# A change to a kernel

A Trainium2 kernel in Tile. Each change is traced through the code before it is run; then its result is given, and at the end why.

## The inputs

The reference program's inputs, by name, type and shape:

~~~text
L0_attn_x: float32 [8, 256, 128]
L0_attn_in_w: float32 [256, 128]
L0_attn_in_b: float32 [256]
L0_attn_conv_w: float32 [256, 1, 4]
L0_attn_conv_b: float32 [256]
L0_attn_xp_w: float32 [32, 256]
L0_attn_xp_b: float32 [32]
L0_attn_out_w: float32 [128, 16]
L0_attn_out_b: float32 [128]
L0_ffn_w1_w: float32 [512, 128]
L0_ffn_w1_s: float32 [512]
L0_ffn_w2_w: float32 [512, 128]
L0_ffn_w2_s: float32 [512]
L0_ffn_h1_w: float32 [512, 512]
L0_ffn_h1_s: float32 [512]
L0_ffn_h2_w: float32 [512, 512]
L0_ffn_h2_s: float32 [512]
L0_ffn_w3_w: float32 [128, 512]
L0_ffn_w3_s: float32 [128]
L1_attn_wq: float32 [128, 1024]
L1_attn_wk: float32 [128, 1024]
L1_attn_wv: float32 [128, 1024]
L1_attn_wo: float32 [1024, 128]
L1_attn_W1: float32 [16, 64, 64]
L1_attn_b1: float32 [16, 1, 64]
L1_attn_theta: float32 [16, 64, 1]
L1_attn_theta_bias: float32 [16, 1, 1]
L1_attn_alpha: float32 [64]
L1_attn_gamma: float32 [16, 1, 64]
L1_attn_beta: float32 [16, 1, 64]
L1_ffn_gate_w: float32 [8, 128]
L1_ffn_gate_b: float32 [8]
L1_ffn_w1: float32 [8, 128, 512]
L1_ffn_b1: float32 [8, 512]
L1_ffn_w2: float32 [8, 512, 128]
L1_ffn_b2: float32 [8, 128]
L1_ffn_sw1: float32 [128, 512]
L1_ffn_sb1: float32 [512]
L1_ffn_sw2: float32 [512, 128]
L1_ffn_sb2: float32 [128]
~~~

## The kernel

This version passes the check below. Parts that the changes do not touch are left out, as marked.

~~~python
from contextlib import ExitStack
import numpy as np
import concourse.bacc as bacc
import concourse.bass as bass
import concourse.tile as tile
from concourse import mybir
from concourse._compat import with_exitstack
from concourse.bass_utils import run_bass_kernel_spmd
from concourse.masks import make_identity
F32 = mybir.dt.float32
AF = mybir.ActivationFunctionType
ALU = mybir.AluOpType
AX = mybir.AxisListType
P = 128
B, S, D = 8, 256, 128
NS = 16
DI = 256
FF = 512
NX = 3 * NS
H, HD, K = 16, 64, 64
HH = H // 2
NCH = S // K
NBP = B // 2
HC = H * HD
E = 8
NE = E + 1
TB = NBP * P
NT = NCH * NBP
NJ = 2 * B * S // P + E - 1
GJ = 3
NG = NJ // GJ
CAP = B * S + P
NXG = E * CAP + (NJ - 2 * B * S // P) * P
ROW = D + 2
SLOTS = (5, 2, 1, 4, 0, 3)
EARLY, ROUTE = 6, 5
AT_SILU, AT_SILU_1, AT_XP = 7, 10, 11
FFN = ((0, 2), (1, 11), (2, 16), (3, 3), (4, 4))
SHARED = ((4, 3), (5, 4), (14, 4), (15, 2), (16, 3))
ROUTED = ((6, 5), (7, 4), (8, 6), (9, 5), (10, 4), (11, 6), (12, 5), (13, 3), (14, 2))
RESULTS = ((15, 2), (16, 4), (17, 2))
C_EW2, C_EB1, C_EB2 = FF, 2 * FF, 2 * FF + 4
NEW = C_EB2 + D
I32 = mybir.dt.int32
C_INB, C_CW, C_CB = 0, 2, 10
C_W1S, C_W2S, C_H1S, C_H2S = 12, 16, 20, 24
C_ALPHA, C_INVK, C_XPB = 28, 29, 30
NCOL = C_XPB + 1
R_B1, R_BE = 0, HC
R_G, R_TH = 0, HC
@with_exitstack
def tile_two_layers(ctx: ExitStack, tc: tile.TileContext, t: dict, out: bass.AP):
    nc = tc.nc
    const = ctx.enter_context(tc.tile_pool(name="const", bufs=1))
    small = ctx.enter_context(tc.tile_pool(name="small", bufs=2))
    ps1 = ctx.enter_context(tc.tile_pool(name="ps1", bufs=4, space=bass.MemoryType.PSUM))
    ps2 = ctx.enter_context(tc.tile_pool(name="ps2", bufs=2, space=bass.MemoryType.PSUM))
    side = {}
    side_ctx = ExitStack()
    side["ffn"] = side_ctx.enter_context(tc.tile_pool(name="ffn", bufs=1, side="right"))
    def bank(name):
        return ps1.tile([P, 512], F32, tag="bank", name=name)
    def two_banks(name):
        return ps2.tile([P, 2, 512], F32, tag="two", name=name)
    def resident(name, shape):
        return const.tile(shape, F32, tag=name, name=name)
    def resident_i(name, shape):
        return const.tile(shape, I32, tag=name, name=name)
    def load(name, shape, pool=const):
        sb = pool.tile(shape, F32, tag=name, name=name)
        nc.sync.dma_start(out=sb, in_=t[name])
        return sb
# ... lines 73 to 75 left out
    nc.gpsimd.memset(neg_half, -0.5)
    block_ones = resident("block_ones", [P, P])
    nc.gpsimd.memset(block_ones, 0.0)
    nc.gpsimd.memset(block_ones[0:64, 0:64], 1.0)
    nc.gpsimd.memset(block_ones[64:128, 64:128], 1.0)
    earlier = resident("earlier", [P, P])
    nc.gpsimd.memset(earlier, 1.0)
# ... lines 83 to 104 left out
    x1 = [resident(f"x1_{n}", [P, NBP, D]) for n in range(NCH)]
    xnT = [resident(f"xnT_{n}", [P, NBP, P]) for n in range(NCH)]
    xg_dram = tc.dram_tile([NXG, ROW], F32, name="xg_dram")
    y_dram = tc.dram_tile([2 * B * S, D], F32, name="y_dram")
    xp_dram = tc.dram_tile([2, NBP, NX, S], F32, name="xp_dram")
    turn = []
    def transfer(**what):
        ins = nc.gpsimd.indirect_dma_start(**what).ins
        tc.add_manual_dep(
            ins, turn[0].name,
            mybir.DependencyInfo(mybir.DependencyClass.NoSync, mybir.DependencyReason.DATA),
            reason="in turn",
        )
        return ins
    def rsqrt(dst, src, scale, eps, width):
        v = small.tile([P, H], F32, tag="rs_v", name="rs_v")
        nc.gpsimd.tensor_scalar(v[:, :width], src, scale, eps, ALU.mult, ALU.add)
        turn[:] = [nc.gpsimd.tensor_tensor(dst, v[:, :width], neg_half[:, :width], ALU.pow).ins]
    pending = []
    def later(f):
        pending.append(f)
    def flush():
        now, pending[:] = pending[:], []
        for f in now:
            f()
    def flush_all():
        while pending:
            flush()
    def ln_stats(src):
        st = small.tile([P, NBP, 6], F32, tag="ln_st", name="ln_st")
        mv = small.tile([P, NBP, 2], F32, tag="ln_mv", name="ln_mv")
        for i in range(NBP):
            nc.vector.bn_stats(st[:, i, :], src[:, i, :])
        for i in range(NBP):
            nc.vector.bn_aggr(mv[:, i, :], st[:, i, :])
        rstd = small.tile([P, NBP], F32, tag="ln_r", name="ln_r")
        rsqrt(rstd, mv[:, :, 1], 1.0, 1e-5, NBP)
        return mv, rstd
    def ln_apply_T(src, stats, xn, dstT):
        mv, rstd = stats
        pt = bank("ln_pt").rearrange("p (i q) -> p i q", i=NBP)
        for i in range(NBP):
            nc.vector.tensor_scalar(
                xn[:, i, :], src[:, i, :], mv[:, i, 0:1], rstd[:, i : i + 1], ALU.subtract, ALU.mult
            )
            nc.tensor.transpose(pt[:, i, :], xn[:, i, :], ident)
        nc.scalar.copy(dstT, pt)
    ffn = side["ffn"]
    nc.sync.dma_start(out=x1[0], in_=t["x"][0])
# ... lines 154 to 157 left out
    def empty_rows(pool):
        rows = pool.tile([P, ROW], F32, tag="empty", name="empty", bufs=1)
        nc.gpsimd.memset(rows, 0.0)
        nc.gpsimd.memset(rows[:, D : D + 1], float(2 * B * S))
        nc.gpsimd.memset(rows[:, D + 1 : ROW], -1.0)
        return rows
# ... lines 164 to 172 left out
    kc = resident("kc", [P, D])
    gw = resident("gw", [P, E + H])
    ready = []
    def scatter(tt, k, rows):
        ins = transfer(
            out=xg_dram,
            out_offset=bass.IndirectOffsetOnAxis(ap=slot[:, tt, k : k + 1], axis=0),
            in_=rows,
            in_offset=None,
        )
        tc.declare_no_dep(ins, group="scatter", reason="distinct rows")
        tc.add_to_no_dep_group("scatter", ins)
    def ffn_steps(n):
        s = {}
        def first(m):
            if m == 0:
                s["g"] = ffn.tile([P, 4, TB], F32, tag="g", name="g", bufs=2)
            ms = slice(m * P, (m + 1) * P)
            p1 = bank("p1")
            nc.tensor.matmul(p1, lhsT=w1[:, ms], rhs=xnT[n], start=True, stop=True)
            p2 = bank("p2")
            nc.tensor.matmul(p2, lhsT=w2[:, ms], rhs=xnT[n], start=True, stop=True)
            gs = ffn.tile([P, TB], F32, tag="gs", name="gs", bufs=2)
            nc.scalar.activation(gs, p1, AF.Silu, scale=cols[:, C_W1S + m : C_W1S + m + 1])
# ... lines 197 to 201 left out
        def hidden(w, c, src, dst, m):
            if m == 0:
                s[dst] = ffn.tile([P, 4, TB], F32, tag="g", name=dst, bufs=2)
            pm = bank("pm")
            for k in range(4):
                nc.tensor.matmul(
                    pm, lhsT=w[:, k, m * P : (m + 1) * P], rhs=s[src][:, k, :],
                    start=(k == 0), stop=(k == 3),
                )
            nc.scalar.activation(s[dst][:, m, :], pm, AF.Gelu, scale=cols[:, c + m : c + m + 1])
        def mix(half):
            if half == 0:
                s["po"] = bank("po0")
            for bp in (2 * half, 2 * half + 1):
                for k in range(4):
                    nc.tensor.matmul(
                        s["po"][:, bp * D : (bp + 1) * D], lhsT=s["g2"][:, k, bp * P : (bp + 1) * P],
                        rhs=w3[:, k, :], start=(bp == 0 and k == 0), stop=False,
                    )
        def join():
            nc.tensor.matmul(
                s["po"], lhsT=ysp[:, n].rearrange("p x k -> p (x k)"),
                rhs=out_w.rearrange("p b d -> p (b d)"), start=False, stop=True,
            )
            later(residual)
        def last():
            mix(1)
            join()
        def residual():
            nc.vector.tensor_tensor(
                x1[n], x1[n], s["po"].rearrange("p (b d) -> p b d", b=NBP), ALU.add
            )
            s["stats"] = ln_stats(x1[n])
            later(norm)
        def norm():
            s["row"] = const.tile([P, NBP, ROW], F32, tag="xn1", name="xn1")
            s["xn"] = s["row"][:, :, 0:D]
            ln_apply_T(x1[n], s["stats"], s["xn"], xnT[n])
            nc.gpsimd.tensor_copy(s["row"][:, :, D], second[:, mine])
            nc.gpsimd.tensor_tensor(x1[n], x1[n], kc[:, None, :].to_broadcast([P, NBP, D]), ALU.add)
            later(gates)
        def gates():
            s["pg"] = bank("pg")[:, : NBP * (E + H)].rearrange("p (b c) -> p b c", b=NBP)
            for bp in range(NBP):
                nc.tensor.matmul(s["pg"][:, bp, :], lhsT=xnT[n][:, bp, :], rhs=gw, start=True, stop=True)
            later(scores)
        def scores():
            sg = small.tile([P, NBP, E + H], F32, tag="sg", name="sg")
            nc.vector.tensor_tensor(
                sg, s["pg"], gb[:, None, :].to_broadcast([P, NBP, E + H]), ALU.add
            )
            nc.scalar.activation(sg, sg, AF.Sigmoid)
            later(lambda: rates(sg))
        def rates(sg):
            nc.vector.tensor_scalar(eta[:, n], sg[:, :, E : E + H], te, None, ALU.mult)
            s["s"] = sg[:, :, 0:E]
            work = const.tile([P, 7, NBP * E], F32, tag="rt", name="rt")
            s["w"] = [work[:, i, :] for i in range(7)]
            choose(0)
            later(lambda: choose(1))
        def t_e(ap):
            return ap.rearrange("p (t e) -> p t e", e=E)
        def e_t(ap):
            return ap.rearrange("p (e t) -> p e t", e=E)
        mine = slice(n * NBP, (n + 1) * NBP)
        def choose(k):
            shape = [P, NBP, E]
            left = t_e(s["w"][2]) if k else s["s"]
            m = wgt[:, mine, k]
            nc.vector.tensor_reduce(m, left, AX.X, ALU.max)
            eq = t_e(s["w"][k])
            nc.vector.tensor_tensor(eq, left, m.unsqueeze(2).to_broadcast(shape), ALU.is_equal)
            nc.vector.tensor_tensor(eq, eq, rank[:, None, :].to_broadcast(shape), ALU.mult)
            mr = small.tile([P, NBP], F32, tag="tk_mr", name="tk_mr") if k else s["row"][:, :, D + 1]
            nc.vector.tensor_reduce(mr, eq, AX.X, ALU.max)
            nc.vector.tensor_tensor(eq, eq, mr.unsqueeze(2).to_broadcast(shape), ALU.is_equal)
            if k == 0:
                nc.vector.scalar_tensor_tensor(t_e(s["w"][2]), eq, -4.0, s["s"], ALU.mult, ALU.add)
            else:
                sel = s["w"][3]
                nc.vector.tensor_tensor(sel, s["w"][0], s["w"][1], ALU.add)
                s["pn"] = bank("pn")[:, : 2 * NBP * E].rearrange("p (a c) -> p a c", a=2)
                nc.tensor.matmul(s["pn"][:, 0, :], lhsT=all_ones, rhs=sel, start=True, stop=True)
                nc.tensor.matmul(s["pn"][:, 1, :], lhsT=earlier, rhs=sel, start=True, stop=True)
                later(find_slots)
        def find_slots():
            cnt, upto = e_t(s["w"][4]), e_t(s["w"][5])
# ... lines 289 to 291 left out
            )
            nc.vector.tensor_tensor(cnt, upto, cnt, ALU.subtract)
            nc.vector.tensor_tensor(cnt, cnt, free.unsqueeze(2).to_broadcast([P, E, NBP]), ALU.add)
            nc.vector.tensor_tensor(free, free, upto[:, :, NBP - 1], ALU.add)
            at = t_e(s["w"][6])
            nc.vector.tensor_tensor(at, cnt.rearrange("p e t -> p t e"), t_e(s["pn"][:, 1, :]), ALU.add)
            slot_f = small.tile([P, NBP, 2], F32, tag="slot_f", name="slot_f")
# ... lines 299 to 302 left out
            nc.vector.tensor_copy(slot[:, mine, :], slot_f)
            for bp in range(NBP):
                for k in range(2):
                    ready.append(lambda bp=bp, k=k: scatter(n * NBP + bp, k, s["row"][:, bp, :]))
        return (
            [lambda m=m: first(m) for m in range(4)]
            + [lambda m=m: hidden(h1w, C_H1S, "g", "g1", m) for m in range(4)]
            + [lambda m=m: hidden(h2w, C_H2S, "g1", "g2", m) for m in range(4)]
            + ([lambda: mix(0), last] if n else [lambda: mix(0), lambda: mix(1), join])
        )
    by_hand = {mybir.EngineType.PE, mybir.EngineType.DVE, mybir.EngineType.Activation, mybir.EngineType.SP}
    with (
        tc.tile_pool(name="l0", bufs=1) as l0, tc.tile_pool(name="l0b", bufs=2) as l0b,
        tc.manual_schedule(engines=by_hand),
    ):
        out_b = l0.tile([P, D], F32, tag="out_b", name="out_b")
# ... lines 319 to 323 left out
        xp_w = l0.tile([P, 2, 64], F32, tag="xp_w", name="xp_w")
# ... lines 325 to 327 left out
        w3s = l0.tile([P, D], F32, tag="w3s", name="w3s")
        nc.sync.dma_start(out=w3s, in_=t["w3s"].partition_broadcast(P))
        out_w = ffn.tile([P, NBP, D], F32, tag="out_w", name="out_w")
        nc.sync.dma_start(out=out_w, in_=t["out_w"])
        nc.sync.dma_start(out=gw[:, 0:E], in_=t["gate_w"])
        nc.sync.dma_start(out=gb, in_=t["gate_b"].partition_broadcast(P))
        wk = load("wk", [P, HC])
        rows_g = l0.tile([P, 2 * HC], F32, tag="rows_g", name="rows_g")
        nc.sync.dma_start(out=rows_g, in_=t["rows_g"].partition_broadcast(P))
        W0 = load("W1", [P, HH, HD])
        rows_b = resident("rows_b", [P, 2 * HC])
        nc.sync.dma_start(out=rows_b, in_=t["rows_b"].partition_broadcast(P))
        wv = load("wv", [P, HC])
        wo = load("wo", [P, HH, D])
        headT = load("headT", [P, 2, HH], l0)
# ... lines 343 to 347 left out
        hp = [l0b.tile([P, B, S + 3], F32, tag="hp", name="hp") for half in range(2)]
        for half in range(2):
            nc.gpsimd.memset(hp[half][:, :, 0:3], 0.0)
        ysp = ffn.tile([P, NCH, 2, K], F32, tag="ysp", name="ysp")
        nc.gpsimd.memset(ysp, 0.0)
        def layernorm0(n, stats):
            xn = l0b.tile([P, NBP, D], F32, tag="ln_xn", name="ln_xn")
            ln_apply_T(x1[n], stats, xn, xnT[n])
            nc.gpsimd.tensor_tensor(
                x1[n], x1[n], out_b[:, None, :].to_broadcast([P, NBP, D]), ALU.add
            )
        hs = []
        def project_in(half):
            for n in range(NCH):
                ph = bank("ph")
                nc.tensor.matmul(
                    ph, lhsT=in_w[:, half * P : (half + 1) * P], rhs=xnT[n], start=True, stop=True
                )
                nc.scalar.activation(
                    hp[half][:, :, 3 + n * K : 3 + (n + 1) * K],
                    ph.rearrange("p (b k) -> p b k", b=B),
                    AF.Identity,
                    bias=cols[:, C_INB + half : C_INB + half + 1],
                )
        def convolve(half):
            hc = l0.tile([P, B, S], F32, tag=f"hc_{half}", name=f"hc_{half}")
            cw = C_CW + 4 * half
            nc.vector.tensor_scalar(
                hc, hp[half][:, :, 3 : 3 + S], cols[:, cw + 3 : cw + 4],
                cols[:, C_CB + half : C_CB + half + 1], ALU.mult, ALU.add,
            )
            for j in range(3):
                ins = nc.vector.scalar_tensor_tensor(
                    hc, hp[half][:, :, j : j + S], cols[:, cw + j : cw + j + 1], hc, ALU.mult, ALU.add
                ).ins
            hs.append(hc)
# ... lines 384 to 404 left out
        def behind_convolution(ins):
            tc.add_manual_dep(
                ins.ins, convolved.name,
                mybir.DependencyInfo(mybir.DependencyClass.Sync, mybir.DependencyReason.DATA),
                reason="memory",
            )
# ... lines 411 to 418 left out
        xpT = l0b.tile([P, B, S + 3], F32, tag="hp", name="xpT")
        for two in range(NBP // 2):
            pxp = bank("pxp").rearrange("p (b s) -> p b s", b=2)
            for half in range(2):
                for i in range(2):
                    b = 2 * (2 * two + i)
                    nc.tensor.matmul(
                        pxp[i * 64 : i * 64 + 64], lhsT=xp_w[:, half, :], rhs=hs[half][:, b : b + 2, :],
                        start=(half == 0), stop=(half == 1),
                    )
            part = xpT[:, 2 * two : 2 * two + 2, 0:S]
            nc.scalar.activation(part, pxp, AF.Identity, bias=cols[:, C_XPB : C_XPB + 1])
            for i in range(2):
                nc.sync.dma_start(
                    out=xp_dram[:, 2 * two + i].rearrange("x r s -> r x s"),
                    in_=part[i * 64 : i * 64 + NX],
                )
        ab = l0.tile([P, 3, S], F32, tag="ab", name="ab")
# ... lines 437 to 449 left out
        th = rows_g[:, R_TH : R_TH + HC]
        nc.vector.tensor_tensor(th, th, wk, ALU.mult)
        nc.vector.tensor_reduce(
            gw[:, E : E + H], th.rearrange("p (h d) -> p h d", h=H), AX.X, ALU.add
        )
        nc.vector.tensor_scalar(
# ... lines 456 to 460 left out
        gam2 = resident("gam2", [P, H, HD])
        behind_convolution(nc.gpsimd.tensor_tensor(wv, wv, wk, ALU.subtract))
        nc.gpsimd.tensor_tensor(wv, wv, rows_g[:, R_G : R_G + HC], ALU.mult)
        behind_convolution(nc.gpsimd.tensor_tensor(gam2, gam, gam, ALU.mult))
        behind_convolution(nc.gpsimd.tensor_tensor(beta, beta, gam, ALU.mult))
        bpad = l0.tile([P, HH, P], F32, tag="bpad", name="bpad")
        behind_convolution(nc.gpsimd.tensor_copy(bpad, headT[:, 1, :].unsqueeze(2).to_broadcast([P, HH, P])))
        B0 = rows_b[:, R_B1 : R_B1 + HC].rearrange("p (h d) -> p h d", h=H)
        def centre(src, groups):
            m = small.tile([P, H], F32, tag="cmean", name="cmean")[:, :groups]
            nc.vector.tensor_reduce(m, src, AX.X, ALU.add)
            nc.vector.tensor_scalar(m, m, 1.0 / HD, None, ALU.mult)
            nc.vector.tensor_tensor(
                src, src, m.unsqueeze(2).to_broadcast([P, groups, HD]), ALU.subtract
            )
        centre(W0, HH)
# ... lines 477 to 481 left out
        ys = l0.tile([P, S], F32, tag="ys", name="ys")
        nc.vector.tensor_tensor_scan(ys, ab[:, 0], ab[:, 1], 0.0, ALU.mult, ALU.add)
        for par in range(2):
            q = slice(par * 64, par * 64 + 64)
            nc.vector.tensor_copy(ysp[q, :, par, :], ys[q, :].rearrange("p (n k) -> p n k", n=NCH))
        for step in steps[12:14]:
# ... lines 488 to 490 left out
        for hp_ in range(HH):
            nc.tensor.matmul(
                pf[:, 0:D], lhsT=wqT[:, hp_, :], rhs=wo[:, hp_, :], start=(hp_ == 0), stop=(hp_ == HH - 1)
            )
        wqo = resident("wqo", [P, D])
        nc.scalar.copy(wqo, pf[:, 0:D])
        pf2 = bank("pf2")[:, 0:D]
        for hp_ in range(HH):
            nc.tensor.matmul(
                pf2, lhsT=bpad[:, hp_, :], rhs=wo[:, hp_, :], start=(hp_ == 0), stop=(hp_ == HH - 1)
            )
# ... lines 502 to 514 left out
    l1 = ctx.enter_context(tc.tile_pool(name="l1", bufs=1, reuse_waits="tile"))
    l1b = ctx.enter_context(tc.tile_pool(name="l1b", bufs=2, reuse_waits="tile"))
    def open_moe():
        side_ctx.close()
        side["moe"] = ctx.enter_context(tc.tile_pool(name="moe", bufs=2, side="right", reuse_waits="tile"))
# ... lines 520 to 523 left out
    def routing_steps():
        r = {}
        def work(name):
            return side["moe"].tile([P, NEW], F32, tag="ew", name=name, bufs=4)
        def constants():
# ... lines 529 to 536 left out
            r["tiles"] = w[:, 100 : 100 + E]
# ... lines 538 to 540 left out
            r["past"] = w[:, 200 : 200 + NJ * E].rearrange("p (j e) -> p j e", e=E)
            r["full"] = w[:, 520 : 520 + E * NT].rearrange("p (e t) -> p e t", e=E)
        def tiles():
            n_tiles, last, past = r["tiles"], r["last"], r["past"]
            nc.vector.tensor_copy(taken, free)
            for e in range(E):
# ... lines 547 to 549 left out
                tc.add_to_no_dep_group("scatter", ins)
            nc.vector.tensor_tensor(last, free, room, ALU.subtract)
            nc.vector.tensor_tensor(
                r["full"], last.unsqueeze(2).to_broadcast([P, E, NT]),
                r["count128"][:, None, :].to_broadcast([P, E, NT]), ALU.is_gt,
            )
            nc.vector.tensor_reduce(n_tiles, r["full"], AX.X, ALU.add)
            nc.vector.tensor_tensor_scan(last, all_ones[:, 0:E], n_tiles, 0.0, ALU.mult, ALU.add)
            nc.vector.tensor_tensor(
# ... lines 559 to 565 left out
        def rows():
            past, first, row = r["past"], r["first"], r["row"]
            nc.vector.tensor_tensor(
                past, past, r["tiles"][:, None, :].to_broadcast([P, NJ, E]), ALU.mult
            )
            nc.vector.tensor_reduce(first, past, AX.X, ALU.add)
            nc.vector.tensor_tensor(first, r["count"], first, ALU.subtract)
            nc.vector.tensor_scalar(first, first, float(P), None, ALU.mult)
            nc.vector.scalar_tensor_tensor(first, row, float(CAP // P), first, ALU.mult, ALU.add)
            nc.vector.tensor_copy(xrow, first)
        def results():
            nc.vector.tensor_scalar(
                tile_rank, r["row"], -1.0 / P, float(E), ALU.mult, ALU.add
            )
            load_first_tiles()
        def weights():
            tot = small.tile([P, NT], F32, tag="tk_tot", name="tk_tot")
            nc.vector.tensor_tensor(tot, wgt[:, :, 0], wgt[:, :, 1], ALU.add)
            nc.vector.tensor_scalar(tot, tot, 1e-6, None, ALU.add)
            nc.vector.reciprocal(tot, tot)
            nc.vector.tensor_tensor(wgt, wgt, tot.unsqueeze(2).to_broadcast([P, NT, 2]), ALU.mult)
        return [constants, tiles, rows, results, weights]
    def shared_steps(n, half):
        held = {}
        pairs = slice(2 * half, 2 * half + 2)
        def first():
            held["hid"] = side["moe"].tile([P, 4, 2 * P], F32, tag="hid", name="hid", bufs=1)
            for i in range(2):
                pm = bank("pm1").rearrange("p (m q) -> p m q", m=2)
                for j in range(2):
                    m = 2 * i + j
                    nc.tensor.matmul(
                        pm[:, j, :], lhsT=shared_w[:, m * P : (m + 1) * P], rhs=xnT[n][:, pairs, :],
                        start=True, stop=True,
                    )
                for j in range(2):
# ... lines 602 to 606 left out
        def second():
            py = bank("py")[:, : 2 * D]
            for i in range(2):
                for m in range(4):
                    nc.tensor.matmul(
                        py[:, i * D : (i + 1) * D], lhsT=held["hid"][:, m, i * P : (i + 1) * P],
                        rhs=shared_w[:, C_EW2 + m * D : C_EW2 + (m + 1) * D],
# ... lines 614 to 623 left out
    def expert_weights(j):
        if j < NJ:
            w = side["moe"].tile([P, NEW], F32, tag="ew", name=f"ew_{j}", bufs=4)
            r = nc.sync.value_load(wrow[0:1, j : j + 1], min_val=0, max_val=E * P)
            nc.sync.dma_start(out=w, in_=t["moe_w"][bass.ds(r, P), :])
            ew[j] = w
    def routed_tokens(g):
        if g < NG:
            xg[g] = side["moe"].tile([P, GJ, ROW], F32, tag="xg", name="xg", bufs=3)
            for i in range(GJ):
                j = g * GJ + i
                r = nc.sync.value_load(xrow[0:1, j : j + 1], min_val=0, max_val=NXG - P)
                nc.sync.dma_start(out=xg[g][:, i, :], in_=xg_dram[bass.ds(r, P), :])
    def routed_tokens_T(g):
        if g < NG:
            pt = bank("pxg")[:, : GJ * P].rearrange("p (j q) -> p j q", j=GJ)
            src = xg.pop(g)
            for j in range(GJ):
                nc.tensor.transpose(pt[:, j, :], src[:, j, 0:D], ident)
            ats[g] = side["moe"].tile([P, GJ], I32, tag="ats", name="ats", bufs=3)
            def places():
                first = small.tile([P, GJ], F32, tag="first", name="first")
                nc.vector.tensor_tensor(
                    first, src[:, :, D + 1], tile_rank[:, g * GJ : (g + 1) * GJ], ALU.is_equal
                )
                nc.vector.scalar_tensor_tensor(
                    ats[g], first, -float(B * S), src[:, :, D], ALU.mult, ALU.add
                )
            later(places)
            xgT[g] = side["moe"].tile([P, GJ, P], F32, tag="xgT", name="xgT")
            nc.scalar.copy(xgT[g], pt)
    def routed_first(j):
        w = ew[j]
        ph = bank("phd")
        hid = side["moe"].tile([P, 4, P], F32, tag="rhid", name="rhid")
        for m in range(4):
            ms = slice(m * P, (m + 1) * P)
            nc.tensor.matmul(
                ph[:, ms], lhsT=w[:, ms], rhs=xgT[j // GJ][:, j % GJ, :], start=True, stop=True
            )
        for m in range(4):
            ms = slice(m * P, (m + 1) * P)
            nc.scalar.activation(
                hid[:, m, :], ph[:, ms], AF.Gelu, bias=w[:, C_EB1 + m : C_EB1 + m + 1]
            )
        hidden[j] = hid
    def routed_second(j):
        w = ew[j]
        hid = hidden.pop(j)
        py = bank("pyr")[:, :D]
        for m in range(4):
            nc.tensor.matmul(
                py, lhsT=hid[:, m, :], rhs=w[:, C_EW2 + m * D : C_EW2 + (m + 1) * D],
                start=(m == 0), stop=(m == 3),
            )
        unsummed.append((j, py))
    def routed_sums():
        for j, py in unsummed:
            g, i = divmod(j, GJ)
            if i == 0:
                ysum[g] = side["moe"].tile([P, GJ, D], F32, tag="ys", name="ys", bufs=3)
            nc.vector.tensor_tensor(ysum[g][:, i, :], py, ew.pop(j)[:, C_EB2:NEW], ALU.add)
            ready.append(lambda g=g, i=i: scatter_results(g, i))
        unsummed.clear()
    def scatter_results(g, i):
        ins = transfer(
            out=y_dram, out_offset=bass.IndirectOffsetOnAxis(ap=ats[g][:, i : i + 1], axis=0),
            in_=ysum[g][:, i, :], in_offset=None, bounds_check=2 * B * S - 1, oob_is_err=False,
        )
        tc.declare_no_dep(ins, group="results", reason="distinct rows")
        tc.add_to_no_dep_group("results", ins)
    def load_first_tiles():
        routed_tokens(0)
        for j in range(3):
            expert_weights(j)
        routed_tokens(1)
# ... lines 700 to 702 left out
            routed_first(0)
        if j % GJ == 0:
            routed_tokens(j // GJ + 2)
        routed_sums()
        expert_weights(j + 3)
        if j % GJ == 1:
            routed_tokens_T(j // GJ + 1)
        if j + 1 < NJ:
            routed_first(j + 1)
        if j < NJ:
            routed_second(j)
    def result_steps(n, k):
        held = {}
        def fetch():
            if n < NCH - 1:
                y = side["moe"].tile([P, NEW], F32, tag="ew", name="yc", bufs=4)[:, 0 : NBP * D]
            else:
                y = side["moe"].tile([P, NBP * D], F32, tag="rhid", name="yc")
            held["y"] = y.rearrange("p (b d) -> p b d", b=NBP)
            row = k * B * S + n * TB
            nc.sync.dma_start(
                out=held["y"], in_=y_dram[row : row + TB, :].rearrange("(b p) d -> p b d", p=P)
            )
        def weigh():
            for bp in range(NBP):
                nc.scalar.activation(
                    held["y"][:, bp, :], held["y"][:, bp, :], AF.Copy,
                    scale=wgt[:, n * NBP + bp, k : k + 1],
                )
        def add():
            nc.vector.tensor_tensor(x1[n], x1[n], held["y"], ALU.add)
        return fetch, weigh, add
    Wst = [l1.tile([P, 2, HH, HD], F32, tag=f"W_{bp}", name=f"W_{bp}") for bp in range(NBP)]
    Bst = [l1.tile([P, H, HD], F32, tag=f"B_{bp}", name=f"B_{bp}") for bp in range(NBP)]
    def heads(ap):
        return ap.rearrange("p (h d) -> p h d", h=H)
    ALL = slice(0, H)
    HALVES = (slice(0, HH), slice(HH, H))
    def pairs_of(heads):
        return slice(heads.start // 2, heads.stop // 2)
    def full(ap):
        return ap.rearrange("p a b -> p (a b)")
    def project(xT, w, name):
        pp = two_banks(name)
        for j in range(2):
            nc.tensor.matmul(pp[:, j, :], lhsT=xT, rhs=w[:, j * 512 : (j + 1) * 512], start=True, stop=True)
        return heads(full(pp))
    def transpose_pairs(src, name, bufs=2, heads=ALL, held=None):
        if held is None:
            held = [
                two_banks(f"p{name}").rearrange("p b (h q) -> p b h q", h=HH),
                l1b.tile([P, HH, P], F32, tag=name, name=name, bufs=bufs),
            ]
        pt, dst = held
        part = pairs_of(heads)
        for hp in range(part.start, part.stop):
            for b in range(2):
                rb = slice(b * 64, b * 64 + 64)
                nc.tensor.transpose(
                    pt[:, b, hp, :], src[rb, 2 * hp : 2 * hp + 2, :].rearrange("p a c -> p (a c)"),
                    ident[rb, rb],
                )
        nc.scalar.copy(dst.rearrange("p h (b q) -> p b h q", b=2)[:, :, part], pt[:, :, part])
        return held
    queries = {}
    def query_pairs(c, h0):
        if c not in queries:
            queries[c] = l1b.tile([P, HH, 2 * P], F32, tag="xqT", name="xqT")
        n, half = divmod(c, 2)
        pq = full(two_banks("pq")).rearrange("p (h q) -> p h q", q=2 * P)
        for i in range(HH // 2):
            nc.tensor.matmul(
                pq[:, i, :], lhsT=wq[:, (h0 + i) * P : (h0 + i + 1) * P],
                rhs=xnT[n][:, 2 * half : 2 * half + 2, :], start=True, stop=True,
            )
        nc.scalar.copy(queries[c][:, h0 : h0 + HH // 2, :], pq)
    def apply_W(xT, t0, W, name, stop=True):
        pz = two_banks(name)
        z4 = pz.rearrange("p a (h d) -> p a h d", h=HH)
        opened = []
        for hp in range(HH):
            for b in range(2):
                for a in range(2):
                    ra, rb = slice(a * 64, a * 64 + 64), slice(b * 64, b * 64 + 64)
                    ins = nc.tensor.matmul(
                        z4[rb, a, hp, :], lhsT=xT[ra, hp, t0 + b * 64 : t0 + b * 64 + 64],
                        rhs=W[ra, hp, :] if W is W0 else W[ra, b, hp, :],
                        start=stop or hp == 0, stop=stop,
                    ).ins
                    if hp == HH - 1:
                        opened.append(ins)
        return z4, opened
    def add_bias(dst, z4, bias):
        by_pair = "p (h a) d -> p h a d"
        nc.vector.tensor_tensor(
            dst.rearrange(by_pair, a=2), z4.rearrange("p a h d -> p h a d"),
            bias.rearrange(by_pair, a=2), ALU.add,
        )
    def per_head(ap):
        return ap.unsqueeze(2).to_broadcast([P, ap.shape[1], HD])
    def square(z, heads=ALL, sq=None):
        if sq is None:
            sq = l1b.tile([P, H, HD], F32, tag="scr", name="sq")
        nc.scalar.activation(sq[:, heads], z[:, heads], AF.Square)
        return sq
    def variance(sq, heads=ALL, v=None):
        if v is None:
            v = small.tile([P, H], F32, tag="var", name="var")
        nc.vector.tensor_reduce(v[:, heads], sq[:, heads], AX.X, ALU.add)
        return v
    def inverse_std(sq):
        v = variance(sq)
        r = small.tile([P, H], F32, tag="rstd", name="rstd")
        rsqrt(r, v, 1.0 / HD, 1e-6, H)
        return r
    class Unit:
        def __init__(self, u):
            self.u = u
            self.n, self.bp = divmod(u, NBP)
            self.opened = []
        def old(self):
            return (W0, B0) if self.n == 0 else (Wst[self.bp], Bst[self.bp])
        def keys(self):
            self.xk = l1b.tile([P, H, HD], F32, tag="xk", name="xk", bufs=3)
            nc.scalar.copy(self.xk, project(xnT[self.n][:, self.bp, :], wk, "pk"))
        def keys_T(self):
            _, self.xkT = transpose_pairs(self.xk, "xkT", bufs=1)
        def queries(self, early):
            if early == (self.n == NCH - 1):
                query_pairs(self.u // 2, HH // 2 * (self.u % 2))
        def project_target(self):
            self.pv = project(xnT[self.n][:, self.bp, :], wv, "pv")
        def target(self):
            self.t = l1b.tile([P, H, HD], F32, tag="u", name="u", bufs=1)
            nc.vector.tensor_tensor(self.t, beta, self.pv, ALU.subtract)
        def apply_keys(self):
            self.z4, _ = apply_W(self.xkT, 0, self.old()[0], "pz")
        def states(self):
            self.xh = l1b.tile([P, H, HD], F32, tag="xh", name="xh")
            add_bias(self.xh, self.z4, self.old()[1])
            self.sq = square(self.xh)
        def states_std(self):
            self.r = inverse_std(self.sq)
        def normalise(self, parts=(ALL,)):
            self.er = small.tile([P, H], F32, tag="er", name="er")
            self.g = l1b.tile([P, H, HD], F32, tag="gx", name="gx")
            self.s12 = small.tile([P, 2, H], F32, tag="s12", name="s12")
            for k in parts:
                xh, g = self.xh[:, k], self.g[:, k]
                nc.vector.tensor_tensor(xh, xh, per_head(self.r[:, k]), ALU.mult)
                if k is parts[0]:
                    nc.vector.tensor_tensor(self.er, self.r, eta[:, self.n, self.bp, :], ALU.mult)
                nc.gpsimd.tensor_tensor(g, xh, gam2[:, k], ALU.mult)
                turn[:] = [nc.gpsimd.tensor_tensor(g, g, self.t[:, k], ALU.add).ins]
        def means(self, k=ALL):
            xh, g, s12 = self.xh[:, k], self.g[:, k], self.s12[:, :, k]
            nc.vector.tensor_reduce(s12[:, 0], g, AX.X, ALU.add)
            scr = l1b.tile([P, H, HD], F32, tag="scr", name="scr")[:, k]
            nc.vector.tensor_tensor(scr, g, xh, ALU.mult)
            nc.vector.tensor_reduce(s12[:, 1], scr, AX.X, ALU.add)
            nc.vector.tensor_tensor(s12, s12, per_hd[:, :, k], ALU.mult)
        def gradient(self, k=ALL):
            xh, g = self.xh[:, k], self.g[:, k]
            nc.vector.tensor_tensor(xh, xh, per_head(self.s12[:, 1, k]), ALU.mult)
            nc.vector.tensor_tensor(g, g, xh, ALU.subtract)
            nc.vector.tensor_tensor(g, g, per_head(self.s12[:, 0, k]), ALU.subtract)
            ins = nc.vector.tensor_tensor(g, g, per_head(self.er[:, k]), ALU.mult).ins
            for before in self.opened:
                tc.add_manual_dep(
                    ins, before.name,
                    mybir.DependencyInfo(mybir.DependencyClass.Sync, mybir.DependencyReason.DATA),
                    reason="one bank",
                )
        def cross(self):
            if self.n < NCH - 1:
                return
            pa = two_banks("pa")
            a4 = pa.rearrange("p a (h q) -> p a h q", h=HH)
            q, t0 = queries[self.u // 2], self.u % 2 * P
            for hp in range(HH):
                for b in range(2):
                    for a in range(2):
                        ra, rb = slice(a * 64, a * 64 + 64), slice(b * 64, b * 64 + 64)
                        nc.tensor.matmul(
                            a4[rb, a, hp, :], lhsT=self.xkT[ra, hp, b * 64 : b * 64 + 64],
                            rhs=q[ra, hp, t0 + b * 64 : t0 + b * 64 + 64], start=True, stop=True,
                        )
            if self.u % 2:
                at = side["moe"].tile([P, HC], F32, tag="at", name="at", bufs=1)
            else:
                at = rows_b[:, R_B1 : R_B1 + HC]
            nc.scalar.activation(at, full(pa), AF.Identity, bias=minus_one, scale=-1.0)
            self.at = at.rearrange("p (a h q) -> p a h q", a=2, h=HH)
        def open_queries(self):
            if self.n == NCH - 1:
                self.z4, self.opened = apply_W(
                    queries[self.u // 2], self.u % 2 * P, Wst[self.bp], "pzq", stop=False
                )
        def steps_of_W(self, k=ALL):
            if self.n == NCH - 1:
                part = pairs_of(k)
                for hp in range(part.start, part.stop):
                    for a in range(2):
                        for b in range(2):
                            rb = slice(b * 64, b * 64 + 64)
                            nc.tensor.matmul(
                                self.z4[rb, a, hp, :], lhsT=self.at[rb, a, hp, :],
                                rhs=self.g[rb, 2 * hp + a, :], start=False, stop=(hp == HH - 1),
                            )
                return
            g = self.g
            self.pw = two_banks("pw")
            w4 = self.pw.rearrange("p b (h d) -> p b h d", h=HH)
            for hp in range(HH):
                for a in range(2):
                    for b in range(2):
                        ra, rb = slice(a * 64, a * 64 + 64), slice(b * 64, b * 64 + 64)
                        nc.tensor.matmul(
                            w4[ra, b, hp, :], lhsT=self.xk[rb, 2 * hp + a, :], rhs=g[rb, 2 * hp + a, :],
                            start=True, stop=True,
                        )
            self.w4 = w4
            self.pb = two_banks("pb")
            for j in range(2):
                nc.tensor.matmul(
                    self.pb[:, j, :], lhsT=block_ones, rhs=full(g[:, j * HH : (j + 1) * HH, :]),
                    start=True, stop=True,
                )
        def update(self):
            if self.n == NCH - 1:
                return
            W, b = self.old()
            if self.n == 0:
                W = W0[:, None].to_broadcast([P, 2, HH, HD])
            nc.vector.tensor_tensor(Wst[self.bp], W, self.w4, ALU.subtract)
            nc.vector.tensor_tensor(Bst[self.bp], b, heads(full(self.pb)), ALU.subtract)
        def apply_queries(self):
            if self.n < NCH - 1:
                self.z4, _ = apply_W(queries[self.u // 2], self.u % 2 * P, Wst[self.bp], "pzq")
        def outputs(self, parts=(ALL,)):
            if parts is HALVES:
                self.o = l1b.tile([P, H, HD], F32, tag="xk", name="o", bufs=3)
            else:
                self.o = l1b.tile([P, H, HD], F32, tag="o", name="o", bufs=1)
            self.sq = None
            for k in parts:
                add_bias(self.o[:, k], self.z4[:, :, pairs_of(k)], Bst[self.bp][:, k])
                self.sq = square(self.o, k, self.sq)
        def outputs_std(self):
            self.r = inverse_std(self.sq)
        def last_tables(self):
            root = small.tile([P, 1], F32, tag="root", name="root", bufs=1)
            nc.scalar.activation(root, self.g[:, H - 1, 0:1], AF.Sqrt, bias=root_eps, scale=0.0)
        def last_std(self):
            v = None
            for k in HALVES:
                v = variance(self.sq, k, v)
            self.r = small.tile([P, H], F32, tag="rstd", name="rstd")
            nc.scalar.activation(self.r, v, AF.Sqrt, scale=1.0 / HD, bias=root_eps)
            nc.vector.reciprocal(self.r, self.r)
        def normalise_outputs(self, k=ALL):
            nc.vector.tensor_tensor(self.o[:, k], self.o[:, k], per_head(self.r[:, k]), ALU.mult)
        def outputs_T(self, k=ALL):
            self.oT = transpose_pairs(self.o, "oT", bufs=1, heads=k, held=getattr(self, "oT", None))
        def open_mix(self):
            self.po = bank("po1")[:, :D]
            nc.tensor.matmul(
                self.po, lhsT=xnT[self.n][:, self.bp, :], rhs=wqo, start=True, stop=False
            )
        def mix_heads(self, k=ALL):
            part = pairs_of(k)
            for hp in range(part.start, part.stop):
                nc.tensor.matmul(
                    self.po, lhsT=self.oT[1][:, hp, :], rhs=wo[:, hp, :], start=False,
                    stop=(hp == HH - 1),
                )
        def residual(self):
            x = x1[self.n][:, self.bp, :]
            nc.vector.tensor_tensor(x, x, self.po, ALU.add)
    units = NCH * NBP
# ... lines 983 to 1001 left out
    live[0].keys_T()
    live[0].queries(early=False)
    live[0].apply_keys()
    for u in range(units - 1):
        new = Unit(u + 1) if u + 1 < units else None
        if new:
            live[u + 1] = new
        z, g, o = live.get(u), live.get(u - 1), live.pop(u - 2, None)
        todo = fill[u]
        def transfers(k):
            for _ in range(min(k, len(ready))):
                ready.pop(0)()
# ... lines 1014 to 1016 left out
        def filler():
            flush()
            for _ in range(slots.pop(0)):
                flush()
                todo.pop(0)()
# ... lines 1022 to 1042 left out
        if new:
            new.queries(early=False)
        if o:
            o.outputs_T()
# ... lines 1047 to 1064 left out
        if u + 2 < units:
            Unit(u + 2).queries(early=True)
        filler()
        if new:
# ... lines 1069 to 1083 left out
    def last_filler(u, k):
        for _ in range(min(k, len(fill[u]))):
            fill[u].pop(0)()
    def get(k):
        for _ in range(min(k, len(results))):
            fetch, weigh, add = results.pop(0)
            fetch()
            weighed.append(weigh)
            added.append(add)
    def weigh(k):
        for _ in range(min(k, len(weighed))):
            weighed.pop(0)()
    def put(k):
        for _ in range(min(k, len(added))):
            added.pop(0)()
# ... lines 1099 to 1175 left out
def _f(a):
    return np.ascontiguousarray(np.asarray(a))
def _by_tile(x):
    return _f(x.reshape(NBP, 2, NCH, K, D).transpose(2, 1, 3, 0, 4).reshape(NCH, P, NBP, D))
def _chunks(v):
    return v.reshape(-1, P).T
def _layouts(i):
# ... lines 1183 to 1190 left out
    out_w = np.zeros((2, NBP, NS, NBP, D), np.float32)
    for bp in range(NBP):
        out_w[:, bp, :, bp] = i[a + "out_w"].T
    out_w = out_w.reshape(P, NBP, D)
    inv_k = (np.float32(1) / np.arange(1, K + 1, dtype=np.float32)).astype(np.float32)
    cols = np.concatenate(
        [
            _chunks(i[a + "in_b"]), conv_w, _chunks(i[a + "conv_b"]),
            _chunks(i[f + "w1_s"]), _chunks(i[f + "w2_s"]), _chunks(i[f + "h1_s"]), _chunks(i[f + "h2_s"]),
            np.tile(i[q + "alpha"], 2)[:, None], np.tile(inv_k, 2)[:, None], xp_b[:, None],
# ... lines 1201 to 1206 left out
    def k_major(w):
        return w.reshape(-1, P, w.shape[-1]).transpose(1, 0, 2)
# ... lines 1209 to 1219 left out
    laid = {
# ... lines 1221 to 1235 left out
        "wq": i[q + "wq"],
        "wk": i[q + "wk"],
        "wv": i[q + "wv"],
        "wo": i[q + "wo"].reshape(HH, P, D).transpose(1, 0, 2),
        "wqT": k_major(i[q + "wq"].T),
# ... lines 1241 to 1246 left out
def kernel(**inputs):
    arrays = _layouts(inputs)
    nc = bacc.Bacc("TRN2", target_bir_lowering=False, num_devices=1)
    t = {
        k: nc.dram_tensor(f"in_{k}", v.shape, mybir.dt.from_np(v.dtype), kind="ExternalInput").ap()
        for k, v in arrays.items()
    }
    out = nc.dram_tensor("out", (NCH, P, NBP, D), F32, kind="ExternalOutput").ap()
# ... lines 1255 to 1260 left out
~~~

## The check

Each version is built for the chip and then run in the instruction-level simulator with its race detector on. The run must end, and the outputs must be finite and agree with the reference within bounds. A version can fail by a data race, a semaphore race, a deadlock, NaN or inf, wrong values, a read of memory that it has not written, or a refusal by the build. The simulator fills memory that was never written with NaN and refuses most reads of bytes that still belong to an earlier tile. Tile gives a tile its slot at its first write; tiles of one tag take their slots in the order in which the code first writes them, while other ready work may be reordered; a deadlock over slots is found when the kernel is built. The race detector takes semaphore waits and drains, with what follows from them, as order. Queue order serves between TensorE's matmuls and transposes, except in the row-tile case below; on another engine it does not order a compute instruction's write after an earlier compute instruction's read, whatever the distance. It also counts as data races, when nothing orders them, two engines on one PSUM bank and 32-partition quadrant, reads included; two matmuls from different row tiles of one tiling mode into one bank and quadrant; and two Pool instructions in which different Q7 cores both read or both write the same 16 partitions, the cores being counted from each operand's start partition. A wait on an engine's compute instruction covers its earlier compute instructions. Most reads of SBUF or PSUM bytes last written under another tensor's name are refused, padding included.

## Change 1, to the kernel above

~~~diff
--- before.py
+++ after.py
@@ -243,7 +243,17 @@
         def gates():
             s["pg"] = bank("pg")[:, : NBP * (E + H)].rearrange("p (b c) -> p b c", b=NBP)
             for bp in range(NBP):
-                nc.tensor.matmul(s["pg"][:, bp, :], lhsT=xnT[n][:, bp, :], rhs=gw, start=True, stop=True)
+                xT, pg = xnT[n][:, bp, :], s["pg"][:, bp, :]
+                if n:
+                    nc.tensor.matmul(pg, lhsT=xT, rhs=gw, start=True, stop=True)
+                    continue
+                same = slice(0, E + HH)
+                nc.tensor.matmul(pg[:, same], lhsT=xT, rhs=gw[:, same], start=True, stop=True)
+                for b in range(2):
+                    nc.tensor.matmul(
+                        pg[b * 64 : b * 64 + 64, E + HH :], lhsT=xT[:, 64 - b * 64 : 128 - b * 64],
+                        rhs=gw[:, E + HH :], start=True, stop=True,
+                    )
             later(scores)
         def scores():
             sg = small.tile([P, NBP, E + H], F32, tag="sg", name="sg")
@@ -742,10 +752,18 @@
         return slice(heads.start // 2, heads.stop // 2)
     def full(ap):
         return ap.rearrange("p a b -> p (a b)")
-    def project(xT, w, name):
+    def project(xT, w, name, turned=False):
         pp = two_banks(name)
         for j in range(2):
-            nc.tensor.matmul(pp[:, j, :], lhsT=xT, rhs=w[:, j * 512 : (j + 1) * 512], start=True, stop=True)
+            wj = w[:, j * 512 : (j + 1) * 512]
+            if turned and j:
+                for b in range(2):
+                    nc.tensor.matmul(
+                        pp[b * 64 : b * 64 + 64, j, :], lhsT=xT[:, 64 - b * 64 : 128 - b * 64], rhs=wj,
+                        start=True, stop=True,
+                    )
+            else:
+                nc.tensor.matmul(pp[:, j, :], lhsT=xT, rhs=wj, start=True, stop=True)
         return heads(full(pp))
     def transpose_pairs(src, name, bufs=2, heads=ALL, held=None):
         if held is None:
@@ -824,14 +842,14 @@
             return (W0, B0) if self.n == 0 else (Wst[self.bp], Bst[self.bp])
         def keys(self):
             self.xk = l1b.tile([P, H, HD], F32, tag="xk", name="xk", bufs=3)
-            nc.scalar.copy(self.xk, project(xnT[self.n][:, self.bp, :], wk, "pk"))
+            nc.scalar.copy(self.xk, project(xnT[self.n][:, self.bp, :], wk, "pk", self.n == 0))
         def keys_T(self):
             _, self.xkT = transpose_pairs(self.xk, "xkT", bufs=1)
         def queries(self, early):
             if early == (self.n == NCH - 1):
                 query_pairs(self.u // 2, HH // 2 * (self.u % 2))
         def project_target(self):
-            self.pv = project(xnT[self.n][:, self.bp, :], wv, "pv")
+            self.pv = project(xnT[self.n][:, self.bp, :], wv, "pv", self.n == 0)
         def target(self):
             self.t = l1b.tile([P, H, HD], F32, tag="u", name="u", bufs=1)
             nc.vector.tensor_tensor(self.t, beta, self.pv, ALU.subtract)
@@ -910,24 +928,32 @@
                                 rhs=self.g[rb, 2 * hp + a, :], start=False, stop=(hp == HH - 1),
                             )
                 return
-            g = self.g
-            self.pw = two_banks("pw")
-            w4 = self.pw.rearrange("p b (h d) -> p b h d", h=HH)
+            g, turned = self.g, self.n == 0
+            self.pw, self.pb = two_banks("pw"), two_banks("pb")
+            self.w4 = self.pw.rearrange("p b (h d) -> p b h d", h=HH)
             for hp in range(HH):
+                if hp == HH // 2:
+                    self.sums()
                 for a in range(2):
                     for b in range(2):
                         ra, rb = slice(a * 64, a * 64 + 64), slice(b * 64, b * 64 + 64)
                         nc.tensor.matmul(
-                            w4[ra, b, hp, :], lhsT=self.xk[rb, 2 * hp + a, :], rhs=g[rb, 2 * hp + a, :],
+                            self.w4[ra, 1 - b if turned and hp >= HH // 2 else b, hp, :],
+                            lhsT=self.xk[rb, 2 * hp + a, :], rhs=g[rb, 2 * hp + a, :],
                             start=True, stop=True,
                         )
-            self.w4 = w4
-            self.pb = two_banks("pb")
+        def sums(self):
             for j in range(2):
-                nc.tensor.matmul(
-                    self.pb[:, j, :], lhsT=block_ones, rhs=full(g[:, j * HH : (j + 1) * HH, :]),
-                    start=True, stop=True,
-                )
+                gj = full(self.g[:, j * HH : (j + 1) * HH, :])
+                if self.n:
+                    nc.tensor.matmul(self.pb[:, j, :], lhsT=block_ones, rhs=gj, start=True, stop=True)
+                    continue
+                for b in range(2):
+                    rb, to = slice(b * 64, b * 64 + 64), b if j == 0 else 1 - b
+                    nc.tensor.matmul(
+                        self.pb[to * 64 : to * 64 + 64, j, :], lhsT=block_ones[rb, rb], rhs=gj[rb],
+                        start=True, stop=True,
+                    )
         def update(self):
             if self.n == NCH - 1:
                 return
~~~

### Trace

1. The hunks in order.
- `gates`: for `n == 0` the one matmul per `bp` becomes three into bank `pg`: columns 0:16 straight, columns 16:24 with the token halves swapped.
- `project`: new flag `turned`; bank `j = 1` of the `two` tile is written by two 64-partition matmuls with swapped `xT` columns.
- `keys`, `project_target`: pass `self.n == 0` as `turned` for `pk` and `pv`.
- `steps_of_W`: `pw` and `pb` are taken together; the bank index of `w4` is flipped for `hp >= 4` when turned; `self.sums()` is issued at `hp == 4`.
- `sums`: for `n == 0`, four matmuls with `block_ones[rb, rb]` and `gj[rb]` into `pb[to*64 : to*64+64, j]`.

2. `gates`, shapes. `E + H = 24`, `E + HH = 16`, so `pg` spans 4 × 24 = 96 columns of one bank. For `bp = 0`: columns 0:16 on partitions 0:128, then 16:24 on partitions 0:64 from `xT[:, 64:128]`, then 16:24 on partitions 64:128 from `xT[:, 0:64]`. For `bp = 3` the same at columns 72:96. Is any byte that `scores` reads left unwritten? No: all 24 columns are covered on all 128 partitions. Each matmul has `start=True, stop=True`; the Trainium skill, PSUM — Partial Sum Buffer, states that such a start clears the written-bits and leaves the data. Nothing accumulates here, so earlier columns survive. All three contract over partitions 0:128, which is one row tile, and queue order serves.

3. What the swap means. Columns `E + HH :` are the rates of heads 8..15. So `eta[:, 0]` holds, for heads 8..15, batch 1's token on partitions 0:64 and batch 0's on 64:128. The bias `gb[:, None, :]` is loaded by `partition_broadcast(P)`, so the swap does not touch it. The writer of `te` is left out; its layout over partitions cannot be checked. The expert scores `sg[:, :, 0:E]` lie in `same`, so routing keeps its token order.

4. `project`, turned. `j = 0` is unchanged: heads 0..7, bank 0. `j = 1`: `b = 0` writes `pp[0:64, 1, :]` from `xT[:, 64:128]`, `b = 1` writes `pp[64:128, 1, :]` from `xT[:, 0:64]`. Outputs are [64, 512] fp32, one bank each, starting at partitions 0 and 64. The contraction is the full 128 rows, and the quadrants are disjoint. Both banks are complete before `nc.scalar.copy(self.xk, ...)` and the subtraction in `target`. `xk` and `t` are now swapped for heads 8..15, like `eta`.

5. Does the swap stay consistent through chunk 0? `transpose_pairs` maps `src[rb, 2hp:2hp+2]` to `xkT[:, hp, b*64:...]`, so pairs `hp = 4..7` carry the swap. `apply_W` with `W is W0` uses `W[ra, hp, :]`, which has no batch index, so `z4[rb, a, hp]` is right for whichever batch sits on `rb`. `B0` comes from `rows_b`, broadcast over partitions; `gam2` and `beta` derive from lines left out. `normalise`, `means` and `gradient` work per partition and head, with `er = r * eta[:, 0, bp, :]` swapped the same way. `g` therefore holds heads 8..15 swapped, and the index algebra agrees.

6. The `w4` loop for `n == 0`. Row tile is set by `rb`, output partitions by `ra`, bank by the second index. For `hp = 0..3`: `b = 0` (rows 0:64) writes bank 0, `b = 1` (rows 64:128) writes bank 1, as before the change. From `hp = 4`: `b = 0` writes bank 1, `b = 1` writes bank 0. The value lands under the true batch, so `update` subtracts correctly. But bank 0, partitions 0:64, now receives rows 0:64 at `hp = 3, a = 0, b = 0` (columns 192:256) and rows 64:128 at `hp = 4, a = 0, b = 1` (columns 256:320). Both are 64 × 64 tiles. These are two row tiles of one tiling mode in one bank and quadrant pair. Bank 1 has the mirror case.

7. What orders these two? The Trainium skill, PSUM — Partial Sum Buffer, states that different row tiles may not reach one bank at once and that software must synchronise them. The check takes queue order between TensorE instructions except across row tiles. Tile gives two TensorE writes to one bank queue order only. The columns are disjoint, so no data dependence joins them. The diff adds no `add_manual_dep`; the only "one bank" edge, in `gradient`, walks `self.opened`, which `open_queries` fills for `n == NCH - 1` alone. That edge shows the form an order takes here: a VectorE instruction waits on the matmuls, and later matmuls wait on it.

8. Do the four matmuls of `sums`, placed between `hp = 3` and `hp = 4`, close it? For `n > 0` they are full-array matmuls, and there no flip occurs. For `n == 0` they are 64 × 64 tiles themselves: `block_ones[rb, rb]`, `gj[rb]`, output 64 partitions. Their waits concern `g` (VectorE, `gradient`) and the slot of `pb`. `g` was written before the `hp = 0` matmuls read it, so a wait on it says nothing of `hp = 3`. The slot: tag `two` has `bufs=2`, `pw` holds one slot, and `pb` needs the release of an earlier tile. That release depends on the earlier tile's accessors, which are its own matmuls and reader; none of them reads `pw`. The loop lines that order the units' calls are left out, but within the printed `steps_of_W` no other instruction is written between `hp = 3` and `hp = 4`. The pair stays unordered.

9. `sums` on its own, `n == 0`. `j = 0`: rows 0:64 to `pb[0:64, 0]`, rows 64:128 to `pb[64:128, 0]`. `j = 1`: rows 0:64 to `pb[64:128, 1]`, rows 64:128 to `pb[0:64, 1]`. Each bank and quadrant has one writer, so no collision arises. `block_ones[0:64, 0:64]` and `[64:128, 64:128]` are memset to 1.0, and both operands start on the same partition. Row start 0 with column start 64 already occurs in `w4[ra, b]` with `a = 1, b = 0`, a position at a multiple of 32. The sums of swapped heads return to the true batch's partitions, so `Bst` is straight.

10. Slots. `pb` is first written halfway through `pw` rather than after it. `update` reads both, so both were live together already; the first-write order `pw`, `pb` is kept. The release of `pb`'s slot per step 8 does not depend on `pw`. No cycle shows.

11. After `update`, `Wst` and `Bst` are straight, and `apply_queries` uses unswapped `queries`. Chunks 1..3 run with `turned` false; unit 4 onward writes bank `b` from row tile `b` throughout, and the last chunk returns before this code.

12. Weighing. Values, coverage, operands and slots close, subject to the unseen `te`, `gam` and `beta`. The fault that remains is in `pw`: on the first unit (`n = 0`, `bp = 0`), row tiles 0 and 64 write the same bank and quadrants across the `hp = 3` to `hp = 4` boundary with only queue order between them. It is present on every schedule and precedes any output comparison. The forecast is a data race, a PSUM bank conflict between row tiles.

Verdict before the run: it fails with a data race (chance of passing: 27 in 100).

### Result

The version failed with a data race.

~~~text
PsumBankConflict: PSUM bank conflict (core 0): PE WRITE(pw_953) and the earlier PE WRITE(pw_953) both use PSUM bank 7, partitions 0-31, and nothing orders them: the earlier instruction is PE instruction #333 and engine PE is only synchronized with PE instructions through #302. PSUM collision: two Tensor Engine matmuls from different row tiles (stationary operands at SBUF partitions 64 and 0, tiling mode 64x64) write the same PSUM bank quadrant (partitions 0-63 and 0-63) without ordering. The PE array runs different row tiles of one tiling mode concurrently; on trn2 this is NRT error 1004 (PSUM_COLLISION) at 4 or more fp32 columns per matmul and silently wrong sums at 1-2 columns.
Prior Instruction I-968 :  PE Matmult out=[dt.float32@pw_953_set+704:[[1024, 64], [1, 64]]] in=[dt.float32@gx_786_set+65920:[[1024, 64], [1, 64]], dt.float32@xk_658_set+65920:[[1024, 64], [1, 64]]] start_tensor_calc=True stop_tensor_calc=True tile_size=(64, 64) tile_position=(64, 0) 
Current Instruction I-975 :  PE Matmult out=[dt.float32@pw_953_set+768:[[1024, 64], [1, 64]]] in=[dt.float32@gx_786_set+512:[[1024, 64], [1, 64]], dt.float32@xk_658_set+512:[[1024, 64], [1, 64]]] start_tensor_calc=True stop_tensor_calc=True tile_size=(64, 64) tile_position=(0, 0) 
~~~

## Trying a fix

Steps 6 to 8 found this. `pw_953_set+704` is bank 1, columns 192:256 (`hp = 3`, rows 64); `+768` is its columns 256:320 (`hp = 4`, rows 0): step 6's mirror case. Each bank needs one row tile, so the flip belongs in `update`, which can swap banks while reading.

~~~diff
--- before.py
+++ after.py
@@ -929,5 +929,5 @@
                             )
                 return
-            g, turned = self.g, self.n == 0
+            g = self.g
             self.pw, self.pb = two_banks("pw"), two_banks("pb")
             self.w4 = self.pw.rearrange("p b (h d) -> p b h d", h=HH)
@@ -939,5 +939,5 @@
                         ra, rb = slice(a * 64, a * 64 + 64), slice(b * 64, b * 64 + 64)
                         nc.tensor.matmul(
-                            self.w4[ra, 1 - b if turned and hp >= HH // 2 else b, hp, :],
+                            self.w4[ra, b, hp, :],
                             lhsT=self.xk[rb, 2 * hp + a, :], rhs=g[rb, 2 * hp + a, :],
                             start=True, stop=True,
@@ -960,6 +960,15 @@
             W, b = self.old()
             if self.n == 0:
-                W = W0[:, None].to_broadcast([P, 2, HH, HD])
-            nc.vector.tensor_tensor(Wst[self.bp], W, self.w4, ALU.subtract)
+                near, far = slice(0, HH // 2), slice(HH // 2, HH)
+                nc.vector.tensor_tensor(
+                    Wst[self.bp][:, :, near], W0[:, None, near].to_broadcast([P, 2, HH // 2, HD]),
+                    self.w4[:, :, near], ALU.subtract,
+                )
+                for c in range(2):
+                    nc.vector.tensor_tensor(
+                        Wst[self.bp][:, c, far], W0[:, far], self.w4[:, 1 - c, far], ALU.subtract
+                    )
+            else:
+                nc.vector.tensor_tensor(Wst[self.bp], W, self.w4, ALU.subtract)
             nc.vector.tensor_tensor(Bst[self.bp], b, heads(full(self.pb)), ALU.subtract)
         def apply_queries(self):
~~~

Rows `rb` now write only bank `b` of `pw`, for every `hp`, and `sums` already has one row tile per bank and quadrant. For pairs 4..7 `update` reads bank `1 - c` into batch `c`, so `Wst` comes out straight. The three writes cover `Wst` once. The new risks are its first write, now partial, and a wrong value through the unseen `te`, `gam` or `beta`; their likely layouts repeat over both halves. A pass is likely. Chance of passing: 84 in 100.

The patched version passed the check.

The run confirms the order of accesses and the values in the simulator; the patched version was not run on a chip. It cures the fault: each bank of `pw` has one row tile, and only the change's bank flip moves, into `update`, where one VectorE subtraction becomes three at `n == 0`. "Each bank needs one row tile" is too strong: a semaphore wait could also order two, and `sums` has two row tiles in each bank of `pb`, on different quadrants, which the check accepts. The forecast guessed at the left-out layouts of `te`, `gam` and `beta`.

## Why change 1 failed

The rule: different row tiles of one tiling mode may not write one bank and quadrant unordered. The Trainium skill, PSUM — Partial Sum Buffer, leaves that order to software and measured error 1004 from 4 fp32 columns. These matmuls write 64, so overlap harms a chip; whether this pair overlaps there was not run. Before the change, `w4[ra, b, hp, :]` gave each row tile its own bank throughout.

The trace in hindsight. Step 6 decided it, and steps 7 and 8 hold: neither a manual edge nor `self.sums()` orders the pair. Step 6 worked the first bank in numbers and gave the second as "the mirror case"; the message reports that mirror, since `hp = 4, a = 0, b = 0` is issued first. Steps 3 and 5 rested on left-out lines that set `te`, `gam` and `beta`, steps 8 and 10 on the left-out unit loop. The message bears step 8 out: no wait that TensorE had taken by the later write covers the earlier one. The patched version keeps the swaps in `gates`, `project` and `sums`, so those values agree in the simulator within the check's bounds.

To carry over. When a change alters the row tile, the bank or the output partitions of row-tiled matmuls, list for each PSUM bank and quadrant the row tiles that write it, over all trips of a loop. Two row tiles of one tiling mode in one bank and quadrant must be ordered by a wait or an explicit drain, or kept apart, for instance in separate banks or, as the check counts it, separate quadrants; other tiled matmuls issued between them give no order in the check.
